# A change to a kernel

A Trainium2 kernel in raw Bass. Each change is traced through the code before it is run; then its result is given, and at the end why.

## The inputs

The reference program's inputs, by name, type and shape:

~~~text
x: float32 [6250, 64]
src: int32 [200000]
dst: int32 [200000]
edge_attr_32: float32 [200000, 32]
edge_type_4: int32 [200000]
L0_gnn_W: float32 [4, 64, 64]
L0_gnn_b: float32 [4, 64]
L0_gnn_w_ih: float32 [192, 64]
L0_gnn_w_hh: float32 [192, 64]
L0_gnn_b_ih: float32 [192]
L0_gnn_b_hh: float32 [192]
L1_gnn_W: float32 [64, 64]
L1_gnn_a: float32 [1, 128]
L3_gnn_u: float32 [16, 1]
L3_gnn_W1: float32 [97, 128]
L3_gnn_b1: float32 [128]
L3_gnn_W2: float32 [128, 64]
L3_gnn_b2: float32 [64]
~~~

## The kernel

This version passes the check below. Parts that the changes do not touch are left out, as marked.

~~~python
import concourse.bass as bass
from concourse import mybir
from contextlib import ExitStack
from itertools import count
from math import prod
F32 = mybir.dt.float32
BF16 = mybir.dt.bfloat16
F16 = mybir.dt.float16
I32 = mybir.dt.int32
ALU = mybir.AluOpType
ACT = mybir.ActivationFunctionType
AX = mybir.AxisListType
P = 128
N = 6250
NB = 49
NP = NB * P
D = 64
FA = 32
KT = 4
STEPS = 4
E = 200000
EC = 1568
# ... lines 23 to 28 left out
STR = 4
# ... lines 30 to 39 left out
BT = 8
NBT = EC // BT
MW = NB + P
SC = 16
SRT_W = FA + 1
CH = 7
SLAB = 49
NS = EC // SLAB
# ... lines 48 to 53 stand in the diff
        self.eng, self.sem, self.n, self.base = eng, sem, 0, 0
    def __call__(self, ins):
        self.n += 1
        ins.then_inc(self.sem, 1)
        self.eng.wait_ge(self.sem, self.base + self.n)
    def enter(self, i, per):
        self.base, self.n, self.per = self.base + self.n + i * per, 0, per
    def leave(self, base0, turns):
        assert self.n == self.per, (self.n, self.per)
        self.base, self.n = base0 + turns * self.per, 0
def build(nc, x, src, dst, attr, etype, W0, b0, wih, whh, bih, bhh, W1g, a1, u3, W13, b13, W23, b23, out):
# ... lines 65 to 76 left out
    def sems(st, *names):
        made_here = [nc.alloc_semaphore(n) for n in names]
        st.held += made_here
        return made_here
# ... lines 81 to 83 left out
    def sb(st, name, shape, dt=F32):
        return st.enter_context(nc.sbuf_tensor(f"{name}_{next(made)}", shape, dt))
    ps_all = top.enter_context(nc.psum_tensor("ps_all", [P, 8 * 512], F32))
    def bank(b, n=1):
        return ps_all[:, b * 512:(b + n) * 512]
# ... lines 89 to 94 left out
    def later(i, at):
        return not isinstance(i, int) or i >= at
    with top:
        rec_d = nc.dram_tensor("rec_d", (P * W + DUM, 1), I32).ap()
        cnt_d = [nc.dram_tensor(f"cnt{k}_d", (ROWS, 512), F16).ap() for k in range(2)]
        csum_d = nc.dram_tensor("csum_d", (NP, NP), F32).ap()
        xs_d = nc.dram_tensor("xs_d", (XN * P, P), F32).ap()
        srt_d = nc.dram_tensor("srt_d", (ET, SRT_W), F32).ap()
        keys_d = nc.dram_tensor("keys_d", (P, EC), F32).ap()
# ... lines 104 to 109 stand in the diff
        dot_d = nc.dram_tensor("dot_d", (NP,), F32).ap()
        dot3_d = nc.dram_tensor("dot3_d", (3, NP), BF16).ap()
        iota = sb(top, "iota", [P, P])
        ident = sb(top, "ident", [P, P])
        tri = sb(top, "tri", [P, P])
        ones = sb(top, "ones", [P, P])
# ... lines 116 to 118 left out
        with ExitStack() as rank:
            posI2 = sb(rank, "posI2", [P, EC], I32)
            srcF = sb(rank, "srcF", [P, EC])
            sF = sb(rank, "sF", [P, EC])
            dF = sb(rank, "dF", [P, EC])
            lF = sb(rank, "lF", [P, EC])
            payI = sb(rank, "payI", [P, EC], I32)
            trash = sb(rank, "trash", [P, EC])
            trash2 = sb(rank, "trash2", [P, EC])
            triB = sb(rank, "triB", [P, P])
            identb = sb(rank, "identb", [P, P], BF16)
            S = [sb(rank, f"S{h}", [P, BT, NB], BF16) for h in range(2)]
# ... lines 131 to 136 stand in the diff
                dve.tensor_tensor(M[h][:, :, 0:NB], across(iota[:, 0:NB], BT), along(dF[:, cols], NB), ALU.is_equal)
                return dve.tensor_tensor(M[h][:, :, NB:MW], across(iota[:, :], BT), along(lF[:, cols], P), ALU.is_equal)
            with Phase() as ph:
                (s_c, s_m, s_ld, s_df, s_def, s_v, s_z) = sems(
                    ph, *("a_" + n for n in ("const", "memset", "load", "defaults", "stored", "dve", "zeroed")))
                srcI = sb(ph, "srcI", [P, EC], I32)
# ... lines 143 to 152 left out
                def _(pool):
# ... lines 154 to 160 left out
                    pool.memset(ident[:, :], 0.0).then_inc(s_z, 1)
# ... lines 162 to 168 left out
                def _(sp):
                    sp.wait_ge(s_m, 3)
                    for tile, a in ((srcI, src), (dstI, dst), (etI, etype)):
                        sp.dma_start(tile[0:P - 1, :], a[0:(P - 1) * EC].rearrange("(p c) -> p c", c=EC)).then_inc(s_ld, 16)
                        sp.dma_start(tile[P - 1:P, 0:TAIL], a[(P - 1) * EC:E].rearrange("(p c) -> p c", p=1)).then_inc(s_ld, 16)
# ... lines 174 to 182 left out
                def _(dve):
# ... lines 184 to 197 left out
                    dve.tensor_copy(lF[:, :], t1[:, :])
                    link(dve.scalar_tensor_tensor(t2[:, :], etI[:, :], float(P), t2[:, :], ALU.mult, ALU.add))
                    dve.scalar_tensor_tensor(payI[:, :], t1[:, :], 512.0, t2[:, :], ALU.mult, ALU.add)
                    dve.scalar_tensor_tensor(trash[:, :], ioC[:, :], float(P * W), flag[:, :], ALU.add, ALU.mult)
                    link(dve.scalar_tensor_tensor(trash2[:, :], ioC[:, :], float(E), flag[:, :], ALU.add, ALU.mult))
            with Phase() as ph:
# ... lines 204 to 209 stand in the diff
                zero = sb(ph, "zero", [P, 256])
                OH = sb(ph, "OH", [NB, TW])
                win = sb(ph, "win", [P, 32])
                six = sb(ph, "six", [P, 1])
                cnt = sb(ph, "cnt", [NB, NB])
                cntI = sb(ph, "cntI", [NB, NB], I32)
# ... lines 216 to 220 left out
                st2 = sb(ph, "st2", [NB, P])
                G = sb(ph, "G", [NB, 100])
# ... lines 223 to 227 left out
                ioW = E1[0:NB, :, :].rearrange("s c k -> s (c k)")
                sd = sb(ph, "sd", [P, 32, 2])
                (wsel, nsel, val, jj, j15, sst, q1, same, main, last, xs, xi, f1, f2, blk) = (
                    sb(ph, n, [P, 32]) for n in ("wsel", "nsel", "val", "jj", "j15", "sst", "q1", "same", "main", "last",
                                                 "xs", "xi", "f1", "f2", "blk"))
                (i1, i2, destI) = (sb(ph, n, [P, 32], I32) for n in ("i1", "i2", "destI"))
# ... lines 234 to 239 stand in the diff
                @block.gpsimd
                def _(pool):
                    pool.iota(ioW, [[1, TW]], base=0, channel_multiplier=0,
                              allow_small_or_imprecise_dtypes=True).then_inc(s_c, 1)
                    pool.iota(win[:, :], [[1, 32]], base=0, channel_multiplier=32,
                              allow_small_or_imprecise_dtypes=True).then_inc(s_c, 1)
                    pool.iota(six[:, :], [[1, 1]], base=0, channel_multiplier=1,
# ... lines 247 to 252 stand in the diff
                    sp.wait_ge(s_wr, 32)
                @block.vector
                def _(dve):
                    link = Chain(dve, s_v)
                    link(dve.memset(zero[:, :], 0.0))
                    for h in range(2):
                        marks(dve, h, h * BT).then_inc(s_mk[h], 1)
                    with dve.Fori(1, NBT // 2) as i:
                        for h in range(2):
                            dve.wait_ge(s_us[h], i)
                            marks(dve, h, i * (2 * BT) + h * BT).then_inc(s_mk[h], 1)
                    dve.wait_ge(s_kp[0], NBT // 2)
                    dve.wait_ge(s_kp[1], NBT // 2)
# ... lines 266 to 277 left out
                    link(dve.tensor_tensor(st2[:, :], st2[:, :], h2[:, :], ALU.subtract))
                    dve.wait_ge(s_st, 1)
                    link(dve.tensor_copy(rst[:, 0:2], psH[0:NB, 200:202]))
                    link(dve.tensor_tensor(rst[:, 2:3], rst[:, 0:1], rs[:, 0:1], ALU.add))
                    dve.tensor_scalar(G[:, 0:NB], exs[:, :], rst[:, 0:1], None, ALU.add)
                    dve.tensor_copy(G[:, NB:2 * NB], nw[:, :])
# ... lines 284 to 291 stand in the diff
                    wv = GT[:, 0:32, 0:NB]
                    nv = GT[:, 0:32, NB:2 * NB]
                    dve.memset(le[:, :, NB:NB + 1], 0.0)
                    dve.wait_ge(s_gt, 1)
                    link(dve.tensor_tensor(le[:, :, 0:NB], wv, along(win[:, :], NB), ALU.is_le))
                    dve.tensor_reduce(f1[:, :], le[:, :, 0:NB], AX.X, ALU.add)
# ... lines 298 to 361 left out
                @block.tensor
                def _(pe):
                    def counted(i, h):
                        pe.wait_ge(s_mk[h], i + 1)
                        if later(i, 1):
                            pe.wait_ge(s_kp[h], i)
# ... lines 368 to 373 stand in the diff
                        for h in range(2):
                            counted(i, h)
                    pe.wait_ge(s_ps, 1)
                    pe.matmul(psH[0:NB, 200:202], tri[0:NB, 0:NB], rs[:, :], start=True, stop=True,
                              skip_group_check=True).then_inc(s_st, 1)
                    pe.wait_ge(s_G, 1)
# ... lines 380 to 386 left out
                    pe.matmul(psH[:, 204:205], tri[:, :], tot[:, :], start=True, stop=True,
                              skip_group_check=True).then_inc(s_xo, 1)
                    pe.wait_ge(s_gt, 1)
                    pe.transpose(bank(1)[:, 0:NB], st2[:, :], ident[0:NB, 0:NB])
                    pe.transpose(bank(1)[:, 64:64 + NB], h2[:, :], ident[0:NB, 0:NB])
                    pe.wait_ge(s_ex, 32)
                    for k in range(2):
                        for c in range(32):
                            mm = pe.matmul(psH[0:1, 208 + k * P:208 + (k + 1) * P], sd[:, c, k:k + 1], E1[:, c, :],
                                           start=c == 0, stop=c == 31, skip_group_check=True)
# ... lines 397 to 402 stand in the diff
                            act.sem_inc(s_tick, 1)
                            act.activation(hist[:, bass.ds(i * 2 + h, 1), :].rearrange("s a c -> s (a c)"), psC[h],
                                           ACT.Copy).then_inc(s_kp[h], 1)
                    act.wait_ge(s_bt, 1)
                    for b in range(7):
                        n = 2 if b == 6 else 5
                        cp = act.activation(GT[:, b * 5:b * 5 + n, :], psT[:, b, 0:n * 100].rearrange("p (c k) -> p c k", k=100),
                                            ACT.Copy)
                    cp.then_inc(s_gt, 1)
            with Phase() as ph:
# ... lines 413 to 428 stand in the diff
                ps2 = sb(ph, "ps2", [P, BT])
                S += [sb(ph, f"S{h}", [P, BT, NB], BF16) for h in (2, 3)]
# ... lines 431 to 445 stand in the diff
                    sp.wait_ge(s_pd, 16)
                def column(j):
                    at = (j % 2) * MW
# ... lines 449 to 503 stand in the diff
                        batch(0, b, False)
                    with pe.Fori(1, NBT // 4 - 1) as i:
                        for b in range(4):
                            batch(i, b, False)
                    for b in range(4):
# ... lines 509 to 546 stand in the diff
                        for j in range(half * 4, half * 4 + 4):
                            q = column(j)
                            to = pq[half][:, j % 4, :]
                            dve.scalar_tensor_tensor(to[:, 0:NB], q[:, 0:NB], 1.0, M[b][:, j, 0:NB], ALU.mult, ALU.mult,
                                                     accum_out=rr[h][:, j, 0:1])
                            last = dve.scalar_tensor_tensor(to[:, NB:MW], q[:, NB:MW], 1.0, M[b][:, j, NB:MW], ALU.mult,
                                                            ALU.mult, accum_out=rr[h][:, j, 1:2])
                        last.then_inc(s_prod, 1)
                    def placed(i, b):
# ... lines 556 to 558 left out
                        dve.wait_ge(s_prod, (i * 4 + b) * 2 + 2)
# ... lines 560 to 563 left out
                        link(dve.scalar_tensor_tensor(ps2[:, :], lo[:, :], float(W), trash[:, cols], ALU.mult, ALU.add))
                        if later(i, 1):
                            dve.wait_ge(s_sc[b], i * (16 * BT))
                        dve.tensor_tensor(posS[b][:, :], hi[:, :], ps2[:, :], ALU.add)
                        dve.tensor_copy(payS[b][:, :], payI[:, cols]).then_inc(s_pos[b], 1)
                    def batch(i, b, ahead, final):
# ... lines 570 to 577 stand in the diff
                            based(1 - h)
                            dve.wait_ge(s_G, i * 4 + b + 2)
                            earlier(1 - h)
# ... lines 581 to 588 stand in the diff
                        batch(0, b, True, False)
                    n0 = link.base + link.n
                    with dve.Fori(1, NBT // 4 - 1) as i:
                        link.enter(i - 1, 4 * PER)
                        for b in range(4):
                            batch(i, b, True, False)
# ... lines 595 to 598 left out
                def _(pool):
                    with pool.Fori(0, NBT // 4) as i:
                        for c in range(2):
                            pool.wait_ge(s_pos[2 * c], i + 1)
                            pool.wait_ge(s_pos[2 * c + 1], i + 1)
                            pool.sem_inc(s_tick, 1)
# ... lines 605 to 608 left out
                    for b in range(4):
                        pool.wait_ge(s_sc[b], 16 * BT * (NBT // 4))
        with Phase() as ph:
            s_sd = sems(ph, "d_marks0", "d_marks1")
            s_mk = sems(ph, *(f"d_keys{q}" for q in range(STR)))
            s_mm = sems(ph, *(f"d_counted{q}" for q in range(STR)))
            s_ev = sems(ph, *(f"d_kept{q}" for q in range(STR)))
            s_even = sems(ph, *(f"d_even{k}" for k in range(4 * STR)))
            s_odd = dma_sems(*(f"d_odd{k}" for k in range(4 * STR)))
            (s_tick, s_ld, s_v, s_c) = sems(ph, *("d_" + n for n in ("tick", "load", "dve", "const")))
# ... lines 619 to 637 left out
            def _(dve):
# ... lines 639 to 649 left out
                def marks(i, u, free):
                    h = u % 2
                    w = i * 4 + u
                    if free is not None:
                        for q in range(STR):
                            dve.wait_ge(s_mm[q], free)
                    dve.tensor_tensor(Sw[h][:, :, :], across(ioH[:, 0:P], STR),
                                      slV[:, :, bass.ds(w, 1)].broadcast_to((P, STR, P)), ALU.is_equal).then_inc(s_sd[h], 1)
                    dve.tensor_tensor(Dw[h][:, :, :], across(idH[:, :], STR),
                                      smV[:, :, bass.ds(w, 1)].broadcast_to((P, STR, P)), ALU.mult).then_inc(s_sd[h], 1)
                    for q in range(STR):
                        dve.tensor_scalar(Kw[q][h][:, :], ioH[:, :], kkT[:, bass.ds(i * 4 + (q * SW + u), 1)], None,
                                          ALU.is_equal).then_inc(s_mk[q], 1)
# ... lines 663 to 668 left out
            def _(act):
                def turn(i, u):
                    for q in range(STR):
# ... lines 672 to 675 left out
                        act.activation(R[q][u][:, :], ps[q][u % 2], ACT.Copy).then_inc(s_ev[q], 1)
# ... lines 677 to 682 left out
            def _(pe):
                pe.wait_ge(s_v, STR)
                def turn(i, u):
                    h = u % 2
                    pe.wait_ge(s_sd[h], i * 4 + (u // 2 * 2 + 2))
                    for q in range(STR):
                        pe.wait_ge(s_mk[q], i * 4 + (u + 1))
# ... lines 690 to 702 left out
            def stores(eng, kind, half, done):
                with eng.Fori(0, IT) as i:
# ... lines 705 to 709 left out
                    for u in range(4):
                        for q in range(STR):
                            eng.wait_ge(s_ev[q], i * 4 + (u + 1))
                            eng.dma_start(cnt_d[half][bass.ds(to[q][u], HP, step=QP), :],
                                          R[q][u][half:P:2, :]).then_inc(done[q * 4 + u], 16)
            @block.sync
            def _(sp):
                sp.dma_start(rec[:, :], rec_d[0:P * W, :].rearrange("(p w) a -> p (w a)", p=P)).then_inc(s_ld, 16)
                sp.dma_start(smF[:, :], same_d[0:W].rearrange("(a n) -> a n", a=1).broadcast_to((P, W))).then_inc(s_ld, 16)
# ... lines 719 to 754 left out
        class Scans:
            def __init__(self, st, lo, hi):
                self.lo, self.hi = lo, hi
                (self.s_us, self.s_pv) = sems(st, "k_used", "k_before")
                self.s_in = sems(st, "k_slab0", "k_slab1")
                self.s_wr = sems(st, "k_stored0", "k_stored1")
# ... lines 761 to 770 left out
            def pool_load(self, pool, i, k):
                pool.dma_start(self.slab[k][:, :, :], self.sv[:, bass.ds(i * SLAB, SLAB), :]).then_inc(self.s_in[k], 16)
# ... lines 773 to 796 left out
            def quarter(self, dve, link, i, per, n, k):
# ... lines 798 to 813 left out
                if k == 3:
                    link(sc)
                    link(dve.tensor_copy(state[:, :], res[:, SLAB - 1, :]))
                    dve.sem_inc(self.s_us, 1)
        class Sorted:
            def __init__(self, st, lo, hi, added):
# ... lines 820 to 822 left out
                self.s_own = sems(st, "q_rows0", "q_rows1")
                (self.s_st, self.s_tick) = sems(st, "q_cleared", "q_tick")
# ... lines 825 to 838 left out
            def more(self, pool, n):
                rows, cols = [nc.values_load_multi_w_load_instructions(
# ... lines 841 to 846 left out
            def pool(self, pool):
# ... lines 848 to 853 left out
                def group(i, k, full, follow):
                    pool.wait_ge(self.s_ft[k], got(i, full))
                    pool.sem_inc(self.s_tick, 1)
# ... lines 857 to 859 left out
                    pool.sem_inc(self.s_tick, 1)
# ... lines 861 to 893 left out
        with l0:
# ... lines 895 to 901 left out
            with Phase() as ph:
                (s_ld, s_v, s_var, s_dev, s_z, s_tp, s_f, s_tr, s_cp, s_p0, s_r1, s_p1, s_cst) = sems(
# ... lines 904 to 907 left out
                S = sb(ph, "S", [P, NB, 2 * D])
# ... lines 909 to 916 left out
                def _(pool):
# ... lines 918 to 920 left out
                    pool.memset(S[:, :, 0:D], 0.0).then_inc(s_z, 1)
# ... lines 922 to 957 left out
                def _(act):
                    norm_act(act, tiles, s_var, s_dev)
                    act.wait_ge(s_f, 1)
                    act.activation(H3[0][:, :, 0:D], feat, ACT.Copy).then_inc(s_p0, 1)
                    for i in range(NL):
                        act.wait_ge(s_tr, i + 1)
                        act.activation(AGH[:, i * LOT * P:(i + 1) * LOT * P].rearrange("p (k m) -> p k m", m=P),
                                       pst[i % 2][:, 0:LOT, :], ACT.Copy).then_inc(s_cp, 1)
                        if i == 2:
                            act.wait_ge(s_r1, 1)
                            act.activation(H3[0][:, :, D:2 * D], rest[:, :, :], ACT.Copy).then_inc(s_p1, 1)
                @block.vector
                def _(dve):
# ... lines 971 to 975 left out
                    dve.sem_inc(s_f, 1)
                    dve.wait_ge(s_tp, 1)
                    dve.tensor_copy(Wg[:, :].rearrange("p (k m) -> p k m", k=2), psw[:, 0:2, :])
                    for u in range(2):
                        rows = slice(u * D, (u + 1) * D)
# ... lines 981 to 984 left out
                    dve.sem_inc(s_r1, 1)
                    dve.wait_ge(s_p1, 1)
                    dve.tensor_tensor(H3[0][:, :, 2 * D:3 * D], rest[:, :, :], H3[0][:, :, D:2 * D], ALU.subtract)
            def gnn_step(st):
                first, final = st == 0, st == STEPS - 1
                lots = {0: (0, 17, None), 1: (17, 34, (0, 56)), 2: (34, 49, (56, XN))}.get(st)
                Hc, Hn = H3[st % 2], H3[(st + 1) % 2]
                with Phase() as ph:
                    t = f"f{st}_"
                    s_ld = sems(ph, *(t + f"load{b}" for b in range(4)))
                    s_us = sems(ph, *(t + f"used{b}" for b in range(4)))
                    (s_b, s_hx, s_xm, s_xa, s_xt, s_xd, s_ax, s_T, s_agg, s_gt, s_sig, s_tt, s_tan, s_h, s_tr, s_p0, s_r1,
                     s_p1, s_p2, s_hl, s_tick, s_v) = sems(ph, *(t + n for n in (
# ... lines 998 to 1012 left out
                    if first:
                        s_cs, s_bb, s_xs, s_bz = sems(ph, t + "summed", t + "bias", t + "xsummed", t + "cleared")
                        s_co = sems(ph, t + "sumout0", t + "sumout1")
                        s_xo = sems(ph, t + "xout0", t + "xout1")
                        s_bo = sems(ph, t + "biasout0", t + "biasout1")
# ... lines 1018 to 1025 left out
                    if st == 2:
                        (s_bd,) = sems(ph, t + "bounds")
# ... lines 1028 to 1041 left out
                    def _(sp):
                        if not first:
                            sp.dma_start(AGH[0:D, :], base_d).then_inc(s_b, 16)
                        def load(i, u, ch):
# ... lines 1046 to 1050 left out
                            sp.sem_inc(s_tick, 1)
                            for half in range(2):
                                if isinstance(i, int) and i * BODY + u == LASTG:
                                    sp.dma_start(C[b][half:P:2, :, 0, :],
                                                 cv5[half][:, LASTG, ch * CH:(ch + 1) * CH, 0, :]).then_inc(s_ld[b], 16)
# ... lines 1056 to 1059 left out
                        def summed(i, u, ch):
                            k = u * CH + ch
                            sp.wait_ge(s_cs, i * (BODY * CH) + (k + 1))
                            sp.sem_inc(s_tick, 1)
# ... lines 1064 to 1066 left out
                        def biased(i, u):
                            sp.wait_ge(s_bb, i * BODY + (u + 1))
                            sp.sem_inc(s_tick, 1)
                            w = P * (1 if isinstance(i, int) and i * BODY + u == LASTG else 2)
                            sp.dma_start(base_d[:, bass.ds((i * BODY + u) * 256, w)], bb[u % 2][:, 0:w]).then_inc(s_bo[u % 2], 16)
# ... lines 1072 to 1083 left out
                        def extra(e):
                            if e >= 4:
                                sp.wait_ge(s_xm, CH * (e - 3))
                                sp.sem_inc(s_tick, 1)
                            for half in range(2):
                                sp.dma_start(C[e % 4][half:P:2, :, :, :].rearrange("p s d n -> p (s d n)"),
                                             xv[half][:, e * 2 * CH * 512:(e + 1) * 2 * CH * 512]).then_inc(s_ld[e % 4], 16)
                        def extra_out(y):
                            sp.wait_ge(s_xs, y + 1)
                            sp.sem_inc(s_tick, 1)
# ... lines 1094 to 1118 left out
                    def _(pool):
                        for y in range(XN // 2):
# ... lines 1121 to 1125 left out
                            if y >= 2:
                                pool.wait_ge(s_xm, y - 1)
                                pool.sem_inc(s_tick, 1)
# ... lines 1129 to 1141 left out
                    def _(pe):
                        def counted(y):
# ... lines 1144 to 1198 left out
                        def msgs(i, u):
# ... lines 1200 to 1213 left out
                            mm.then_inc(s_T, 1)
# ... lines 1215 to 1225 left out
                        def turned(i, u):
                            g = i * BODY + u
                            pe.wait_ge(s_h, g + 1)
                            if later(g, 1):
                                pe.wait_ge(s_p2, g)
                            for d in range(pairs(g)):
                                mm = pe.transpose(psTr[:, d, :], GH[u % 2][:, d * P:(d + 1) * P], ident[:, :])
                            mm.then_inc(s_tr, 1)
# ... lines 1234 to 1253 left out
                    def _(act):
                        if first:
                            act.wait_ge(s_bz, 1)
                        for y in range(XN // 2):
# ... lines 1258 to 1264 left out
                            act.activation(AXs[k][:, :], acc[k], ACT.Copy).then_inc(s_xa, 1)
                        act.wait_ge(s_xt, XN // 2)
                        def post(i, u):
# ... lines 1268 to 1273 left out
                            if later(g, 2):
                                act.wait_ge(s_T, g - 1)
                            if first:
                                act.activation(CX[u % 2][0:nu * D, :], psC[u % 2][0:nu * D, :], ACT.Copy)
                            act.activation(AXs[u % 2][0:nu * D, :], acc[u % 2][0:nu * D, :], ACT.Copy).then_inc(s_ax, 1)
                            h = AGH[hi, bass.ds(g * 256, w)]
                            if later(g, 2):
                                act.wait_ge(s_tr, g - 1)
                                act.sem_inc(s_tick, 1)
                            act.activation(GH[u % 2][hi, 0:w], h, ACT.Copy).then_inc(s_hl, 1)
# ... lines 1284 to 1289 left out
                            if not final:
                                act.wait_ge(s_h, g + 1)
                                act.sem_inc(s_tick, 1)
# ... lines 1293 to 1295 left out
                                act.activation(Hn[:, blocks, 0:D], psTr[:, 0:nu, D:2 * D], ACT.Copy).then_inc(s_p0, 1)
                                act.wait_ge(s_r1, g + 1)
                                act.activation(Hn[:, blocks, D:2 * D], r1[:, 0:nu, :], ACT.Copy).then_inc(s_p1, 1)
# ... lines 1299 to 1305 left out
                    def _(dve):
                        link = Chain(dve, s_v)
                        def extra(y):
                            k, e, j = y % 2, y // CH, y % CH
                            if first:
# ... lines 1311 to 1317 left out
                                dve.sem_inc(s_xs, 1)
# ... lines 1319 to 1328 left out
                            dve.sem_inc(s_xd, 1)
                        if first:
# ... lines 1331 to 1333 left out
                            dve.sem_inc(s_bz, 1)
                        else:
                            dve.wait_ge(s_b, 16)
# ... lines 1337 to 1339 left out
                        def summed(i, u, ch):
# ... lines 1341 to 1350 left out
                            half = c2[:, :, 0:nu, :].rearrange("p s d n -> p (s d) n") if nu == 2 else c2[:, :, 0, :]
# ... lines 1352 to 1354 left out
                            dve.sem_inc(s_cs, 1)
                        def agg(i, u):
# ... lines 1357 to 1359 left out
                            dve.wait_ge(s_T, g + 1)
                            if first:
# ... lines 1362 to 1364 left out
                                dve.sem_inc(s_bb, 1)
# ... lines 1366 to 1384 left out
                        def rest(i, u):
# ... lines 1386 to 1393 left out
                            dve.tensor_tensor(r1[:, 0:nu, :], psTr[:, 0:nu, D:2 * D], Hn[:, blocks, 0:D],
                                              ALU.subtract).then_inc(s_r1, 1)
                            dve.wait_ge(s_p1, g + 1)
                            dve.tensor_tensor(Hn[:, blocks, 2 * D:3 * D], r1[:, 0:nu, :], Hn[:, blocks, D:2 * D],
                                              ALU.subtract).then_inc(s_p2, 1)
# ... lines 1399 to 1458 left out
        with ExitStack() as late:
            H = sb(late, "H", [P, NB, D])
            a_s = sb(late, "a_s", [P, 2, NB])
            with Phase() as ph:
                (s_tail, s_turn, s_rows, s_back, s_car) = sems(ph, *("l_" + n for n in ("tails", "turned3", "rows", "back", "carries")))
                (s_ld, s_z, s_v, s_var, s_dev, s_tp, s_w, s_in, s_t, s_c, s_h, s_hc, s_dt, s_row, s_cut, s_dot) = sems(
                    ph, *("l_" + n for n in ("load", "zero", "dve", "var", "dev", "turned", "weights", "staged", "turned2",
                                             "sbuf", "products", "copied", "dots", "dotrows", "dotparts", "dotsout")))
                S = sb(ph, "S", [P, NB, 2 * D])
# ... lines 1468 to 1487 left out
                def _(pool):
                    pool.memset(raw[:, :], 0.0).then_inc(s_z, 1)
                    pool.memset(S[:, :, 0:D], 0.0).then_inc(s_z, 1)
# ... lines 1491 to 1503 left out
                def _(pe):
                    pe.wait_ge(s_tail, 1)
                    pe.transpose(pc[0:2 * FA, 0:P], state[:, :], ident[:, :])
                    pe.transpose(pc[0:2 * FA, P:2 * P], contE[:, :], ident[:, :]).then_inc(s_turn, 1)
# ... lines 1508 to 1512 left out
                    for i in range(NL):
# ... lines 1514 to 1524 left out
                        if i == 1:
                            pe.wait_ge(s_rows, 1)
                            pe.transpose(pc[:, 2 * P:2 * P + 2 * FA], carryR[:, 0:P],
                                         ident[0:2 * FA, 0:2 * FA]).then_inc(s_back, 1)
                    pe.wait_ge(s_dt, 1)
                    pe.transpose(psw[0:NB, 0:P], a_s[:, 1, :], ident[:, :]).then_inc(s_row, 1)
                @block.scalar
                def _(act):
                    norm_act(act, tiles, s_var, s_dev)
                    for i in range(NL):
# ... lines 1535 to 1537 left out
                        act.activation(stT[:, i % 2, :, :], pst[i % 2][:, 0:LOT, :], ACT.Copy).then_inc(s_c, 1)
                @block.vector
                def _(dve):
                    link = Chain(dve, s_v)
                    dve.tensor_copy(contE[:, :], whole[:, 0:1].broadcast_to((P, 2 * FA))).then_inc(s_tail, 1)
                    norm_dve(dve, link, S[:, :, D:2 * D], tiles, s_var, s_dev)
                    dve.sem_inc(s_in, 1)
# ... lines 1545 to 1557 left out
                    dve.sem_inc(s_rows, 1)
# ... lines 1559 to 1569 left out
                    dve.sem_inc(s_dt, 1)
# ... lines 1571 to 1577 left out
                    dve.sem_inc(s_cut, 1)
# ... lines 1579 to 1610 left out
            with Phase() as ph:
                s_ld = sems(ph, *(f"n_load{k}" for k in range(4)))
                (s_rd, s_one, s_clr, s_v, s_b, s_r, s_u, s_e, s_pr, s_hd, s_mm, s_m, s_x, s_o, s_tn, s_on) = sems(
# ... lines 1614 to 1640 left out
                def _(sp):
                    sp.dma_start(ad[:, :], dot_d.rearrange("(a n) -> a n", a=1).broadcast_to((P, NP))).then_inc(s_rd, 16)
                    for g in range(3):
                        at, to = piece(5 * g).start, piece(min(5 * g + 4, NU - 1)).stop
                        sp.dma_start(ad3[32 * g:32 * g + 3, 0:to - at], dot3_d[:, at:to]).then_inc(s_rd, 16)
# ... lines 1646 to 1650 left out
                def _(dve):
# ... lines 1652 to 1656 left out
                    dve.wait_ge(s_rd, 64)
# ... lines 1658 to 1661 left out
                    def largest(s):
# ... lines 1663 to 1670 left out
                        dve.scalar_tensor_tensor(bias[s % 2][:, :], a_s[:, 0, s:s + 1], 0.2, lk[:, :], ALU.mult,
                                                 ALU.add).then_inc(s_b, 1)
# ... lines 1673 to 1695 left out
                def _(act):
                    def positive(n):
                        s, k = divmod(n, NU)
                        if k == 0:
                            act.wait_ge(s_b, s + 1)
# ... lines 1701 to 1704 left out
                        act.activation(room[k % 2], ad[:, piece(k)], ACT.Relu, bias=as8[:, s:s + 1],
                                       scale=0.8).then_inc(s_r, 1)
# ... lines 1707 to 1722 left out
                def _(pe):
# ... lines 1724 to 1727 left out
                    for s in range(NB + 1):
                        for k in range(NU):
                            if s < NB:
                                pe.wait_ge(s_r, s * NU + k + 1)
                                rows, cols = parts3(k)
                                pe.matmul(room[k % 2], ones3[rows, :], ad3[rows, cols], start=False, stop=True,
                                          skip_group_check=True).then_inc(s_u, 1)
# ... lines 1735 to 1745 left out
            with Phase() as ph:
# ... lines 1747 to 1847 left out
                def _(pe):
                    def perceptron(j):
                        n, part = divmod(j, 3)
# ... lines 1851 to 1901 left out
~~~

## The check

Each version is built for the chip and then run in the instruction-level simulator with its race detector on. The run must end, and the outputs must be finite and agree with the reference within bounds. A version can fail by a data race, a semaphore race, a deadlock, NaN or inf, wrong values, a read of memory that it has not written, or a refusal by the build. The simulator fills memory that was never written with NaN and refuses most reads of bytes that still belong to an earlier tile.

## Change 1, to the kernel above

~~~diff
--- before.py
+++ after.py
@@ -48,6 +48,8 @@
 LOT = 7
 NL = NB // LOT
 HALF = 25 * P
+RB = (EC + P - 1) // P
+KB = D + NB
 assert W >= NB * NB + ET // P and SW % 4 == 0 and NBT % 4 == 0 and EC % SC == 0 and TAIL % SC == 0
 class Chain:
     def __init__(self, eng, sem):
@@ -104,6 +106,7 @@
         pos_d = nc.dram_tensor("pos_d", (P, EC), I32).ap()
         seg_d = nc.dram_tensor("seg_d", (ET, 2 * FA), F32).ap()
         car_d = nc.dram_tensor("car_d", (P, 2 * FA), F32).ap()
+        row_d = nc.dram_tensor("row_d", (RB * P * P,), BF16).ap()
         same_d = nc.dram_tensor("same_d", (TW,), F32).ap()
         dest_d = nc.dram_tensor("dest_d", (TW,), I32).ap()
         base_d = nc.dram_tensor("base_d", (D, NP), F32).ap()
@@ -131,6 +134,7 @@
             M = [sb(rank, f"M{h}", [P, BT, MW], BF16) for h in range(2)]
             base = sb(rank, "base", [NB, MW], I32)
             hist = sb(rank, "hist", [NB, NBT, MW], F16)
+            lane, times, less = (sb(rank, n, [KB, 1]) for n in ("lane", "times", "less"))
             def marks(dve, h, at):
                 cols = bass.ds(at, BT)
                 dve.tensor_tensor(S[h][:, :, :], across(iota[:, 0:NB], BT), along(sF[:, cols], NB), ALU.is_equal)
@@ -204,6 +208,7 @@
                 s_mk = sems(ph, "b_marks0", "b_marks1")
                 s_us = sems(ph, "b_used0", "b_used1")
                 s_kp = sems(ph, "b_kept0", "b_kept1")
+                (s_rt, s_rc, s_rd) = sems(ph, *("b_" + n for n in ("rowsturned", "rowscopied", "rowsout")))
                 (s_tick, s_v, s_ps, s_st, s_G, s_oh, s_bt, s_gt, s_tt, s_xo, s_ex, s_xe, s_tab, s_wr, s_c) = sems(
                     ph, *("b_" + n for n in ("tick", "dve", "sums", "starts", "rows", "reached", "looked", "looksb",
                                              "totals", "offsets", "extras", "extrasps", "tables", "stored", "const")))
@@ -234,6 +239,8 @@
                 tot = sb(ph, "tot", [P, 1])
                 psH = bank(0)
                 psC = [bank(1 + h)[0:NB, 0:MW] for h in range(2)]
+                rowS = sb(ph, "rowS", [P, RB, P], BF16)
+                isHi = sb(ph, "isHi", [KB, 1])
                 total = sb(ph, "total", [NB, MW])
                 psT = bank(1, 7).rearrange("p (b n) -> p b n", b=7)
                 block = ph.enter_context(nc.Block())
@@ -247,6 +254,11 @@
                               allow_small_or_imprecise_dtypes=True).then_inc(s_c, 1)
                 @block.sync
                 def _(sp):
+                    sp.wait_ge(s_rc, 4)
+                    rows = row_d.rearrange("(b c p) -> c b p", c=P, p=P)
+                    sp.dma_start(rows[:, 0:RB - 1, :], rowS[:, 0:RB - 1, :]).then_inc(s_rd, 16)
+                    sp.dma_start(rows[0:EC - (RB - 1) * P, RB - 1, :], rowS[0:EC - (RB - 1) * P, RB - 1, :]).then_inc(s_rd, 16)
+                    sp.wait_ge(s_rd, 32)
                     sp.wait_ge(s_tab, 1)
                     sp.dma_start(same_d.rearrange("(p c) -> p c", p=P), same[:, :]).then_inc(s_wr, 16)
                     sp.dma_start(dest_d.rearrange("(p c) -> p c", p=P), destI[:, :]).then_inc(s_wr, 16)
@@ -284,8 +296,12 @@
                     dve.tensor_copy(G[:, 98:99], six[0:NB, :])
                     dve.memset(G[:, 99:100], 1.0)
                     link(dve.tensor_scalar(st2[:, :], st2[:, :], rst[:, 1:2], None, ALU.add))
-                    dve.tensor_scalar(base[:, 0:NB], G[:, 0:NB], float(P), None, ALU.mult)
-                    dve.tensor_copy(base[:, NB:MW], st2[:, :]).then_inc(s_G, 1)
+                    dve.tensor_scalar(base[:, 0:NB], G[:, 0:NB], float(P), 1024.0, ALU.mult, ALU.add)
+                    dve.tensor_scalar(base[:, NB:MW], st2[:, :], 1024.0, None, ALU.add).then_inc(s_G, 1)
+                    link(dve.tensor_scalar(isHi[:, :], six[0:KB, :], float(D), None, ALU.is_ge))
+                    dve.scalar_tensor_tensor(lane[:, :], isHi[:, :], -float(D), six[0:KB, :], ALU.mult, ALU.add)
+                    dve.tensor_scalar(times[:, :], isHi[:, :], 2047.0, 1.0, ALU.mult, ALU.add)
+                    dve.tensor_scalar(less[:, :], isHi[:, :], -1024.0, 1024.0, ALU.mult, ALU.add)
                     link(dve.tensor_scalar(OH[:, :], ioW, rst[:, 0:1], None, ALU.is_ge))
                     dve.scalar_tensor_tensor(OH[:, :], ioW, rst[:, 2:3], OH[:, :], ALU.is_lt,
                                              ALU.mult).then_inc(s_oh, 1)
@@ -368,6 +384,11 @@
                         for j in range(BT):
                             mm = pe.matmul(psC[h], S[h][:, j, :], M[h][:, j, :], start=j == 0, stop=j == BT - 1)
                         mm.then_inc(s_us[h], 1)
+                    for b in range(RB):
+                        n = min(P, EC - b * P)
+                        mm = pe.transpose(bank(3 + b // 4)[0:n, b % 4 * P:(b % 4 + 1) * P], sF[:, b * P:b * P + n], ident[:, :])
+                        if b % 4 == 3 or b == RB - 1:
+                            mm.then_inc(s_rt, 1)
                     for h in range(2):
                         counted(0, h)
                     with pe.Fori(1, NBT // 2) as i:
@@ -397,6 +418,12 @@
                     mm.then_inc(s_xe, 1)
                 @block.scalar
                 def _(act):
+                    for k in range(4):
+                        act.wait_ge(s_rt, k + 1)
+                        n = 4 if k < 3 else 1
+                        m = P if k < 3 else EC - 12 * P
+                        act.activation(rowS[0:m, k * 4:k * 4 + n, :],
+                                       bank(3 + k)[0:m, 0:n * P].rearrange("p (b e) -> p b e", e=P), ACT.Copy).then_inc(s_rc, 1)
                     with act.Fori(0, NBT // 2) as i:
                         for h in range(2):
                             act.wait_ge(s_us[h], i + 1)
@@ -413,16 +440,16 @@
                 s_mk = sems(ph, *(f"c_marks{k}" for k in range(4)))
                 s_pos = sems(ph, *(f"c_placed{k}" for k in range(4)))
                 s_sc = dma_sems(*(f"c_scattered{k}" for k in range(4)))
-                (s_tick, s_v, s_b, s_T, s_sT, s_G, s_Gm, s_pre, s_hist, s_Q, s_prod) = sems(
-                    ph, *("c_" + n for n in ("tick", "dve", "base", "turned", "turnsb", "equal", "earlier", "counts",
-                                             "counted", "looked", "read")))
-                sT = [sb(ph, f"sT{h}", [NB, BT, P], BF16) for h in range(2)]
-                sK = [sb(ph, f"sK{h}", [NB, BT, P], BF16) for h in range(2)]
+                s_rk = sems(ph, *(f"c_rows{k}" for k in range(4)))
+                (s_tick, s_v, s_b, s_sT, s_G, s_Gm, s_pa, s_pb, s_ha, s_hb, s_Q, s_prod) = sems(
+                    ph, *("c_" + n for n in ("tick", "dve", "base", "turned", "equal", "earlier", "counts0", "counts1",
+                                             "counted0", "counted1", "looked", "read")))
+                rk = [sb(ph, f"rk{k}", [KB, BT * P], BF16) for k in range(4)]
+                sT = [sb(ph, f"sT{k}", [KB, BT, P], BF16) for k in range(4)]
                 Gm = [sb(ph, f"Gm{h}", [P, BT, P], BF16) for h in range(2)]
-                part = [sb(ph, f"part{k}", [NB, MW], I32) for k in range(2)]
-                lo16 = [sb(ph, f"lo16{h}", [NB, MW], F16) for h in range(2)]
-                hi16 = [sb(ph, f"hi16{h}", [NB, MW], F16) for h in range(2)]
-                pre = [sb(ph, f"pre{h}", [NB, MW], F16) for h in range(2)]
+                part = sb(ph, "part", [KB, MW], I32)
+                lohi = [sb(ph, f"lohi{h}", [KB, MW], F16) for h in range(2)]
+                pre = [None] + [sb(ph, f"pre{j}", [KB, MW], F16) for j in range(1, BT)]
                 pq = [sb(ph, f"pq{h}", [P, 4, MW]) for h in range(2)]
                 rr = [sb(ph, f"rr{h}", [P, BT, 2]) for h in range(2)]
                 (lo, hi, rI) = (sb(ph, n, [P, BT], I32) for n in ("lo", "hi", "rI"))
@@ -431,15 +458,25 @@
                 M += [sb(ph, f"M{h}", [P, BT, MW], BF16) for h in (2, 3)]
                 posS = [sb(ph, f"posS{k}", [P, BT], I32) for k in range(4)]
                 payS = [sb(ph, f"payS{k}", [P, BT], I32) for k in range(4)]
-                psT = bank(0).bitcast(BF16).rearrange("p (k e) -> p k e", e=P)
                 psG = bank(1, 2).rearrange("p (k e) -> p k e", e=P)
                 psQ = [bank(3 + 2 * h, 2).rearrange("p (b n) -> p b n", b=2) for h in range(2)]
-                psH = bank(7)[0:NB, 0:MW]
+                psH = [bank(b)[0:KB, 0:MW] for b in (7, 0)]
                 (s_kd, s_pd) = dma_sems("c_keys", "c_ranks")
                 block = ph.enter_context(nc.Block())
                 @block.sync
                 def _(sp):
                     sp.dma_start(keys_d, srcF[:, :]).then_inc(s_kd, 16)
+                    def rows(u, b):
+                        sp.dma_start(rk[b][:, :].rearrange("p (a e) -> p a e", a=1),
+                                     row_d.rearrange("(a u e) -> a u e", a=1, e=BT * P)[:, bass.ds(u, 1), :].broadcast_to(
+                                         (KB, 1, BT * P))).then_inc(s_rk[b], 16)
+                    for b in range(4):
+                        rows(b, b)
+                    with sp.Fori(1, NBT // 4) as i:
+                        for b in range(4):
+                            sp.wait_ge(s_sT, i * 4 + (b - 3))
+                            sp.sem_inc(s_tick, 1)
+                            rows(i * 4 + b, b)
                     sp.wait_ge(s_pos[3], NBT // 4)
                     sp.dma_start(pos_d, posI2[:, :]).then_inc(s_pd, 16)
                     sp.wait_ge(s_kd, 16)
@@ -449,55 +486,62 @@
                     return psQ[j // 4][:, (j % 4) // 2, at:at + MW]
                 @block.tensor
                 def _(pe):
-                    def turned(m):
+                    def equal(b):
                         for j in range(BT):
-                            mm = pe.transpose(psT[0:NB, j, :], S[m][:, j, :], identb[:, :])
-                        mm.then_inc(s_T, 1)
-                    def equal(h):
-                        for j in range(BT):
-                            mm = pe.matmul(psG[:, j, :], sT[h][:, j, :], sT[h][:, j, :], start=True, stop=True)
+                            mm = pe.matmul(psG[:, j, :], sT[b][0:NB, j, :], sT[b][0:NB, j, :], start=True, stop=True)
                         mm.then_inc(s_G, 1)
-                    def looked(i, b, h, half):
-                        n = i * 4 + b
-                        if half == 0:
-                            pe.wait_ge(s_b, n + 1)
-                            if later(i, 1) or b:
-                                pe.wait_ge(s_pre, n * (BT - 1))
-                            pe.sem_inc(s_tick, 1)
-                            pe.matmul(psH, identb[0:NB, 0:NB], lo16[h][:, :], start=True, stop=True)
-                        for j in range(half * 4, half * 4 + 4):
-                            before = lo16[h] if j == 0 else pre[j % 2]
-                            if j:
-                                pe.wait_ge(s_pre, n * (BT - 1) + j)
-                            if j < BT - 1:
-                                pe.matmul(psH, S[b][:, j, :], M[b][:, j, :], start=False, stop=True,
-                                          skip_group_check=True).then_inc(s_hist, 1)
-                            pe.matmul(column(j), sT[h][:, j, :], before[:, :], start=True, stop=False, skip_group_check=True)
-                            pe.matmul(column(j), sK[h][:, j, :], hi16[h][:, :], start=False, stop=False,
-                                      skip_group_check=True)
-                            mm = pe.matmul(column(j), Gm[h][:, j, :], M[b][:, j, :], start=False, stop=True,
-                                           skip_group_check=True)
-                        mm.then_inc(s_Q, 1)
+                    def based(k, h):
+                        pe.matmul(psH[k], identb[0:KB, 0:KB], lohi[h][:, :], start=True, stop=True)
+                    def tallied(k, b, j):
+                        return pe.matmul(psH[k][0:NB, :], S[b][:, j, :], M[b][:, j, :], start=False, stop=True,
+                                         skip_group_check=True)
+                    def looked(b, h, j):
+                        pe.matmul(column(j), sT[b][:, j, :], (pre[j] if j else lohi[h])[:, :], start=True, stop=False,
+                                  skip_group_check=True)
+                        return pe.matmul(column(j), Gm[h][:, j, :], M[b][:, j, :], start=False, stop=True,
+                                         skip_group_check=True)
                     def batch(i, b, final):
                         n = i * 4 + b
                         h = b % 2
-                        if not final:
-                            pe.wait_ge(s_mk[(b + 1) % 4], i + (b + 1) // 4 + 1)
-                            pe.wait_ge(s_sT, n + 1)
-                            pe.sem_inc(s_tick, 1)
-                            turned((b + 1) % 4)
+                        pe.wait_ge(s_mk[b], i + 1)
+                        pe.wait_ge(s_b, n + 1)
+                        if later(i, 1) or b:
+                            pe.wait_ge(s_pa, n * 3)
+                            pe.wait_ge(s_pb, n * 4)
+                        pe.sem_inc(s_tick, 1)
+                        based(0, h)
+                        tallied(0, b, 0).then_inc(s_ha, 1)
+                        based(1, h)
+                        for j in range(4):
+                            mm = tallied(1, b, j)
+                        mm.then_inc(s_hb, 1)
                         pe.wait_ge(s_Gm, n + 1)
                         if later(i, 1) or b:
                             pe.wait_ge(s_prod, n * 2 - 1)
-                        looked(i, b, h, 0)
+                        looked(b, h, 0)
+                        pe.wait_ge(s_pa, n * 3 + 1)
+                        tallied(0, b, 1).then_inc(s_ha, 1)
+                        looked(b, h, 1)
+                        pe.wait_ge(s_pb, n * 4 + 1)
+                        tallied(1, b, 4).then_inc(s_hb, 1)
+                        pe.wait_ge(s_pa, n * 3 + 2)
+                        tallied(0, b, 2).then_inc(s_ha, 1)
+                        looked(b, h, 2)
+                        pe.wait_ge(s_pb, n * 4 + 2)
+                        tallied(1, b, 5).then_inc(s_hb, 1)
+                        pe.wait_ge(s_pa, n * 3 + 3)
+                        looked(b, h, 3).then_inc(s_Q, 1)
+                        pe.wait_ge(s_pb, n * 4 + 3)
+                        tallied(1, b, 6).then_inc(s_hb, 1)
                         if not final:
                             pe.wait_ge(s_sT, n + 2)
-                            equal(1 - h)
+                            equal((b + 1) % 4)
                         if later(i, 1) or b:
                             pe.wait_ge(s_prod, n * 2)
-                        looked(i, b, h, 1)
-                    pe.wait_ge(s_mk[0], 1)
-                    turned(0)
+                        for j in range(4, 7):
+                            looked(b, h, j)
+                        pe.wait_ge(s_pb, n * 4 + 4)
+                        looked(b, h, 7).then_inc(s_Q, 1)
                     pe.wait_ge(s_sT, 1)
                     equal(0)
                     for b in range(4):
@@ -509,38 +553,35 @@
                         batch(NBT // 4 - 1, b, b == 3)
                 @block.scalar
                 def _(act):
-                    def copied(h):
-                        act.activation(sT[h][:, :, :], psT[0:NB, :, :], ACT.Copy)
-                        act.activation(sK[h][:, :, :], psT[0:NB, :, :], ACT.Copy, scale=1024.0).then_inc(s_sT, 1)
-                    def batch(i, b, final):
-                        h = b % 2
+                    def batch(i, b):
                         n = i * 4 + b
-                        for j in range(1, BT):
-                            act.wait_ge(s_hist, n * (BT - 1) + j)
-                            act.activation(pre[j % 2][:, :], psH, ACT.Copy).then_inc(s_pre, 1)
-                            if j == 2 and not final:
-                                act.wait_ge(s_T, n + 2)
-                                copied(1 - h)
-                    act.wait_ge(s_T, 1)
-                    copied(0)
+                        for k, j in ((0, 1), (1, 4), (0, 2), (1, 5), (0, 3), (1, 6), (1, 7)):
+                            if k == 0:
+                                act.wait_ge(s_ha, n * 3 + j)
+                            else:
+                                act.wait_ge(s_hb, n * 4 + (j - 3))
+                            act.activation(pre[j][:, :], psH[k], ACT.Copy).then_inc((s_pa, s_pb)[k], 1)
                     for b in range(4):
-                        batch(0, b, False)
-                    with act.Fori(1, NBT // 4 - 1) as i:
+                        batch(0, b)
+                    with act.Fori(1, NBT // 4) as i:
                         for b in range(4):
-                            batch(i, b, False)
-                    for b in range(4):
-                        batch(NBT // 4 - 1, b, b == 3)
+                            batch(i, b)
                 @block.vector
                 def _(dve):
                     link = Chain(dve, s_v)
+                    link(dve.memset(part[:, :], 0))
                     PER = 2 + 3
+                    def marked(i, b):
+                        marks(dve, b, i * (4 * BT) + b * BT).then_inc(s_mk[b], 1)
+                        dve.wait_ge(s_rk[b], i * 16 + 16)
+                        dve.tensor_scalar(sT[b][:, :, :].rearrange("p k e -> p (k e)"), rk[b][:, :], lane[:, 0:1], times[:, 0:1],
+                                          ALU.is_equal, ALU.mult).then_inc(s_sT, 1)
                     def earlier(h):
                         dve.tensor_tensor(Gm[h][:, :, :], psG[:, :, :], across(tri[:, :], BT), ALU.mult).then_inc(s_Gm, 1)
                     def based(h):
-                        dve.tensor_scalar(part[0][:, :], base[:, :], 1023, None, ALU.bitwise_and)
-                        link(dve.tensor_scalar(part[1][:, :], base[:, :], 10, None, ALU.arith_shift_right))
-                        dve.tensor_copy(lo16[h][:, :], part[0][:, :])
-                        dve.tensor_copy(hi16[h][:, :], part[1][:, :]).then_inc(s_b, 1)
+                        dve.tensor_scalar(part[0:NB, :], base[:, :], 2047, None, ALU.bitwise_and)
+                        link(dve.tensor_scalar(part[D:KB, :], base[:, :], 11, None, ALU.arith_shift_right))
+                        dve.tensor_scalar(lohi[h][:, :], part[:, :], less[:, 0:1], None, ALU.subtract).then_inc(s_b, 1)
                     def read(i, b, half):
                         h = b % 2
                         dve.wait_ge(s_Q, (i * 4 + b) * 2 + half + 1)
@@ -570,8 +611,7 @@
                         h = b % 2
                         read(i, b, 0)
                         if ahead:
-                            m = (b + 2) % 4
-                            marks(dve, m, i * (4 * BT) + (b + 2) * BT).then_inc(s_mk[m], 1)
+                            marked(i + (b + 2) // 4, (b + 2) % 4)
                         if not final:
                             unit = hist[:, bass.ds(i * 4 + b, 1), :].rearrange("s a c -> s (a c)")
                             link(dve.tensor_tensor(base[:, :], base[:, :], unit, ALU.add))
@@ -581,8 +621,8 @@
                         read(i, b, 1)
                         placed(i, b)
                     based(0)
-                    for h in range(2):
-                        marks(dve, h, h * BT).then_inc(s_mk[h], 1)
+                    for b in range(2):
+                        marked(0, b)
                     dve.wait_ge(s_G, 1)
                     earlier(0)
                     for b in range(4):
~~~

### Trace

1. Hunks in order.
- Constants: `RB` = (1568+127)//128 = 13, `KB` = 64+49 = 113.
- New DRAM `row_d`, 13·128·128 bf16.
- New `lane`, `times`, `less` [113,1].
- Phase b: semaphores `s_rt`, `s_rc`, `s_rd`; tiles `rowS`, `isHi`.
- SP of phase b stores `rowS` to `row_d`.
- DVE adds 1024 to `base` and builds `isHi`, `lane`, `times`, `less` from `six`.
- PE transposes `sF` into banks 3 to 6; ACT copies them to `rowS`.
- Phase c: `s_T`, `s_pre`, `s_hist` are replaced by `s_pa/s_pb/s_ha/s_hb`, `s_rk`; tiles `rk`, four `sT`, `part`, `lohi`, seven `pre`.
- `psT` leaves bank 0; `psH` becomes banks 7 and 0.
- SP broadcasts `row_d` into `rk[b]`.
- PE `batch` rewritten; ACT copies only `pre[j]`; DVE `marked` builds `sT`, `based` builds `lohi`.

2. Phase b transposes. b = 0..12 lands in bank 3 + b//4 = 3..6; b = 12 has n = 1568 − 1536 = 32. `s_rt` rises at b = 3, 7, 11, 12, and ACT waits k+1 before reading bank 3+k, so it reads a bank PE has finished. `sF` is written in the previous phase. Does the later writer of `psT = bank(1, 7)` clash? ACT's `rowS` copies precede its `hist` loop, DVE waits `s_kp` to 98, and PE passes `pe.wait_ge(s_ps, 1)` after that; the `psT` matmuls are left out.

3. `row_d`. `s_rc` reaches 4; the stores read `rowS[:, 0:12, :]` and `rowS[0:32, 12, :]`, exactly what ACT wrote (m = 32, n = 1 at k = 3). Element (b·128+c)·128+p holds `sF[p, col]`. In phase c, u runs to 48·4+3 = 195, ending at 196·1024 = 200704 = 1568·128. The unwritten tail is never read, and `sp.wait_ge(s_rd, 32)` completes the stores.

4. `six` read at `link(dve.tensor_scalar(isHi…, six[0:KB, :]…))`. The earlier `tensor_copy(G[:, 98:99], six[0:NB, :])` reads the same iota result; the `s_c` wait lies in left-out lines. The link orders `isHi` before its three readers. Results: `lane` = p or p−64, `times` = 1 or 2048, `less` = 1024 or 0. Rows 49..63 have `lane` 49..63; `sF` is compared with `iota[:, 0:NB]`, so such rows stay zero for values below 49.

5. Values. `part` low = (base+1024) & 2047, minus 1024, lies in −1024..1023; adding at most 7·128 = 896 counts stays under 2048, exact in fp16. High·2048 + low − 1024 restores base. `memset(part, 0)` covers rows 49..63, giving −1024 there, multiplied by zero rows of `sT`. `part[D:KB]` starts at partition 64 with 49 partitions, input at 0: a single input, so no two-quadrant pair. In the last `based` line `part` and `less` both start at partition 0. `based` still has one link, so `PER = 2 + 3` holds.

6. `rk` reuse. Load u = i·4+b waits `s_sT ≥ u−3`, the increment of `marked` for batch u−4, the reader of `rk[b]`. `s_rk[b]` has one DMA in flight; `marked(i, b)` waits 16i+16. In `batch(i, b)` the call `marked(i + (b+2)//4, (b+2)%4)` gives column (i·4+b+2)·8, as before. Load 4 needs `s_sT ≥ 1`, supplied by the prologue: no cycle.

7. `sT`, `S`, `M` slot (b+2)%4 written in DVE batch n after `read(i, b, 0)`, which waits `s_Q ≥ 2n+1`. The last readers on PE are in PE batch n−2, earlier than `looked(b, h, 3)` of batch n. The Trainium skill, "TensorE: Matmul & The Clock Gate", states that matmuls start and end in program order, so that wait covers them. PE reads `sT[b]` after `s_sT ≥ n+1`, waited in the previous batch as n+2 (prologue: 1).

8. Bank 7, counts for n = 0. `based(0)`, `tallied(0,b,0)` → `s_ha` 1; ACT waits 1, copies `pre[1]`, `s_pa` 1; PE waits `s_pa ≥ 1` before `tallied(0,b,1)`, and 2 before `tallied(0,b,2)`. Three per batch; the next `based(0)` waits `s_pa ≥ 3n`. For n = 195, waits reach 588 = 196·3. Bank 0: `s_hb` 4n+1 after j = 0..3, `pre[4]`; each further `tallied(1, …)` waits `s_pb` 4n+1, +2, +3; the next `based(1)` waits 4n. No PE write overlaps an ACT read of either bank.

9. `pre[j]` reads. `pre[1..3]` follow `s_pa` 3n+1..3n+3; `pre[4..6]` follow `s_pb ≥ 4n+3`; `pre[7]` follows 4n+4. Can ACT overwrite `pre[j]` in batch n+1 while `looked` of batch n reads it? ACT waits on `s_ha`/`s_hb` from matmuls of batch n+1, issued after every `looked` of batch n, and in-order completion closes it. The content is right: `pre[j]` = lohi + counts of columns below j, rows 64..112 untouched.

10. Accumulation bits. `based` has `start=True` with 113 outputs, covering four quadrants; the Trainium skill, "PSUM — Partial Sum Buffer", says any matmul write sets the bits of its columns, so `tallied` with `start=False` adds. Both operands of `tallied` and the output start at partition 0. Two columns share a `psQ` bank, but each group ends before the next starts. Mixed bf16 stationary and fp16 moving operands keep the dtypes of the removed `lo16` matmul.

11. `lohi[h]` overwrite. DVE batch n calls `based(1 - h)` after `s_Q ≥ 2n+1`; its readers sit in PE batch n−1, already complete. `psG`: `equal` in batch n follows `s_Gm ≥ n+1`. `psQ[0]` waits `s_prod ≥ 2n−1`, `psQ[1]` waits 2n.

12. Deadlock? PE batch n needs `s_mk` (DVE batch n−2), `s_b ≥ n+1` (DVE batch n−1), `s_Gm ≥ n+1` (DVE batch n−1, after `s_G ≥ n+1` from PE batch n−1), `s_sT ≥ n+2` (DVE batch n−1, after `s_Q ≥ 2n−1`). ACT's order ha1, hb1, ha2, hb2, ha3, hb3, hb4 matches PE's increments. All needs point backwards. The `ahead` values of the last batches are left out.

13. Semaphore increments. `s_sT`, `s_pa`, `s_pb`, `s_ha`, `s_hb` each have one incrementing engine. The two DMAs on `s_rd` are waited only at the full 32.

14. Space. Per partition, `hist` is 196·177·2 = 69384 B and the eight [P, EC] tiles 50176 B. Phase c grows by about 8 KiB (`rk`) plus 1 KiB (`pre`), and sums near 170 KiB, well under 208. Phase b gains 3328 B for `rowS` and 4 B for `isHi`; several of its tiles are left out, so that total cannot be formed.

15. Weighing. No fault follows from the printed lines. The riskiest new access is the PE rewrite of bank 0 by `tallied(1, b, 4..6)` and `based(1, h)` against ACT's copies, closed by `pe.wait_ge(s_pb, n * 4 + 1)` and its successors. Remaining doubt concerns the broadcast DMA with a dynamic index and phase b space. The version is expected to pass.

Verdict before the run: it passes the check (chance of passing: 66 in 100).

### Result

The version passed the check. It also gave the right result on a Trainium2 chip.

## Why change 1 passed

A near version read memory that it had not written, or went out of bounds:

~~~text
RuntimeError: Attempt to read data for sbuf tensor rowS_73 (id: 79) accessed memory that's partially uninitialized
~~~

From that version to this one:

~~~diff
--- before.py
+++ after.py
@@ -256,6 +256,8 @@
                 def _(sp):
                     sp.wait_ge(s_rc, 4)
-                    sp.dma_start(row_d.rearrange("(b c p) -> c b p", c=P, p=P), rowS[:, :, :]).then_inc(s_rd, 16)
-                    sp.wait_ge(s_rd, 16)
+                    rows = row_d.rearrange("(b c p) -> c b p", c=P, p=P)
+                    sp.dma_start(rows[:, 0:RB - 1, :], rowS[:, 0:RB - 1, :]).then_inc(s_rd, 16)
+                    sp.dma_start(rows[0:EC - (RB - 1) * P, RB - 1, :], rowS[0:EC - (RB - 1) * P, RB - 1, :]).then_inc(s_rd, 16)
+                    sp.wait_ge(s_rd, 32)
                     sp.wait_ge(s_tab, 1)
                     sp.dma_start(same_d.rearrange("(p c) -> p c", p=P), same[:, :]).then_inc(s_wr, 16)
~~~

The most fragile new access is the store of `rowS` to `row_d`. With `RB` = 13, the last block has 1568 − 12·128 = 32 columns, so ACT's last copy uses `m = P if k < 3 else EC - 12 * P` and fills only `rowS[0:32, 12, :]`. Partitions 32 to 127 of block 12 have no writer.

The near version stored `rowS[:, :, :]` in one DMA and so read those partitions. The message names the tile: "rowS_73 … accessed memory that's partially uninitialized". It names no instruction, but that DMA is the only printed reader of `rowS`. The rule comes from the message: a DMA that stores an SBUF tile may read only bytes that were written.

This version splits the store into `rowS[:, 0:RB - 1, :]` and `rowS[0:EC - (RB - 1) * P, RB - 1, :]`, exactly what ACT wrote. `sp.wait_ge(s_rd, 32)` waits for both DMAs. The unwritten tail of `row_d` is never loaded: `rows(i * 4 + b, b)` ends at u = 195, element 196·1024 = 200704 = 1568·128. For the same reason the near version's stale bytes would likely not reach an output on a chip (not run).

The trace in hindsight. One figure is false: step 14 gives 1 KiB for the growth of `pre`, but five more tiles of 177·2 = 354 B add 1770 B, and the change from `lo16`, `hi16` and two `part` tiles to `lohi` and one `part` gives back 1416 B. Step 3 decided it: it matched the two stores to what ACT wrote (m = 32, n = 1 at k = 3) and showed that the loads end at 200704. Step 15 ranked bank 0 as the riskiest access, while the near version broke at `rowS`. Steps 2, 4, 12 and 14 rested on left-out lines: the `psT` matmuls, the `s_c` wait, the last `ahead` values and the tiles of phase b. Step 4 also assumed `sF` below 49, and step 14's 170 KiB was an estimate. The result settles the doubts about the broadcast DMA with a dynamic index and about phase b space: the version built and gave the right result on a chip.

To carry over. When a staging tile is filled in blocks of 128 and the length is not a multiple of 128, compare the partitions written for the last block with the slice that the outgoing DMA reads. Then check that later loads from the DRAM copy stop before the unwritten tail.
